# A change to a kernel

A Trainium2 kernel in raw Bass. Each change is traced through the code before it is run; then its result is given, and at the end why.

## The inputs

The reference program's inputs, by name, type and shape:

~~~text
L0_attn_x: float32 [4, 2048, 512]
L0_attn_ln_g: float32 [512]
L0_attn_ln_b: float32 [512]
L0_attn_W_qkv: float32 [512, 1536]
L0_attn_b_qkv: float32 [1536]
L0_attn_W_gate: float32 [512, 512]
L0_attn_b_gate: float32 [512]
L0_attn_W_proj: float32 [512, 512]
L0_attn_b_proj: float32 [512]
L0_ffn_U1: float32 [512, 128]
L0_ffn_V1: float32 [128, 2048]
L0_ffn_b1: float32 [2048]
L0_ffn_U2: float32 [2048, 128]
L0_ffn_V2: float32 [128, 512]
L0_ffn_b2: float32 [512]
~~~

## The kernel

This version passes the check below. Parts that the changes do not touch are left out, as marked.

~~~python
import concourse.bass as bass
from concourse import mybir
from contextlib import ExitStack
F32 = mybir.dt.float32
F32R = mybir.dt.float32r
ALU = mybir.AluOpType
ACT = mybir.ActivationFunctionType
AX = mybir.AxisListType
P = 128
BATCHES = 4
SEQ = 2048
DM = 512
HEAD = 32
DFF = 2048
RANK = 128
KT = DM // P
HPG = P // HEAD
FT = DFF // P
PAIRS = FT // 2
CHUNKS = BATCHES * SEQ // P
POSITIONS = SEQ // P
GROUP = 2 * P
GROUPS = CHUNKS // 2
EPS = 1e-5
NH = DM // HEAD
class Chunk:
    def __init__(self, p, off):
        self.p, self.off = p, off
        self.slot = off % 4
        self.half = off % 2
        m = 4 * p + off if isinstance(p, int) else None
        self.exists = m is None or 0 <= m < CHUNKS
        self.first = m is not None and m < BATCHES
        self.row = (p + off // 4) * P
    def done(self, per=1, i=1):
        return self.p * (4 * per) + (per * self.off + i)
    def dmas(self):
        return self.p * 16 + 16 * (self.off // 4 + 1)
    def turned(self):
        return self.dmas() - (16 if self.slot == 0 else 0)
class Group:
    def __init__(self, p, off):
        self.p, self.off = p, off
        g = 2 * p + off if isinstance(p, int) else None
        self.exists = g is None or 0 <= g < GROUPS
    def done(self, per=1, i=1):
        return self.p * (2 * per) + (per * self.off + i)
    def chunk(self, a):
        return Chunk(self.p, 2 * self.off + a)
def wait(eng, sem, value):
    if isinstance(value, int) and value <= 0:
        return
    eng.wait_ge(sem, value)
def is_last(p):
    return isinstance(p, int) and p == POSITIONS
def steps(step):
    for p in range(POSITIONS + 1):
        for b in range(BATCHES):
            step(p, b)
def block_kernel(nc, x, ln_g, ln_b, w_qkv, b_qkv, w_gate, b_gate, w_proj, b_proj,
                 u1, v1, b1, u2, v2, b2, x_turned, out, carry_dram, rows_dram):
    ctx = ExitStack()
    with ctx:
        def sb(name, shape, dt=F32):
            return ctx.enter_context(nc.sbuf_tensor(name, shape, dt))
        def sb_over(name, over, shape, dt):
            with nc.sbuf_tensor(name, shape, F32) as first:
                pass
            return first, sb(over, shape, dt)
        def sem(name):
            return ctx.enter_context(nc.semaphore(name))
        wx_hi, wx_lo = sb("wx_hi", [P, KT, 4, DM], F32R), sb("wx_lo", [P, KT, 4, DM], F32R)
        wp_hi, wp_lo = sb("wp_hi", [P, KT, DM], F32R), sb("wp_lo", [P, KT, DM], F32R)
        u1_hi, u1_lo = sb("u1_hi", [P, KT, RANK], F32R), sb("u1_lo", [P, KT, RANK], F32R)
# ... lines 75 to 77 left out
        GATE, KEY, QUERY, VALUE = range(4)
# ... lines 79 to 83 left out
        causal_r = sb("causal", [P, P], F32R)
        causal = causal_r[:, :].bitcast(F32)
# ... lines 86 to 96 left out
        key_hi, key_lo = sb("key_hi", [P, DM], F32R), sb("key_lo", [P, DM], F32R)
        key_sums = sb("key_sums", [P, DM])
# ... lines 99 to 108 left out
        probs = sb("probs", [P, HPG, KT * P])
        x1t_hi, x1t_lo = sb("x1t_hi", [P, KT, GROUP], F32R), sb("x1t_lo", [P, KT, GROUP], F32R)
        pt_hi, pt_lo = sb("pt_hi", [P, GROUP], F32R), sb("pt_lo", [P, GROUP], F32R)
        qt_hi, qt_lo = pt_hi, pt_lo
        SLOTS = 4
# ... lines 114 to 116 left out
        def bank(name):
            return ctx.enter_context(nc.psum_tensor(name, [P, DM], F32))
        wide = ctx.enter_context(nc.psum_tensor("wide", [P, 5 * DM], F32))
        ps_t, ps_c, ps_d, ps_b, ps_a = (wide[:, j * DM:(j + 1) * DM] for j in range(5))
        scores = wide[:, 0:HPG * DM]
# ... lines 122 to 124 left out
        ps_h = [bank("ps_h0"), bank("ps_h1")]
        ps_q = bank("ps_q")
        def state_of(c, turn=0):
            return state[:, (4 * c.p + c.off + BATCHES * (turn - 1)) % (BATCHES + 1), :, :]
        def state_cols(c):
            return ps_q[:, GROUP + c.half * KT * HEAD:GROUP + (c.half + 1) * KT * HEAD]
# ... lines 131 to 169 left out
        FIRST = 4 * KT
        early_tiles = range(FIRST, FIRST + 3)
        late_tiles = [range(FIRST + 3, FIRST + 9), range(FIRST + 9, FIRST + 12), range(FIRST + 12, len(tiles))]
        RING = 6
# ... lines 174 to 177 left out
        def stage_of(t):
            return t if t < FIRST else t % RING
        def stage(t):
            return stages[stage_of(t)]
        turned_tiles = range(FIRST, FIRST + KT)
        def tile_landed(eng, t):
            here = [u for u in range(t + 1) if stage_of(u) == stage_of(t)]
            eng.wait_ge(stage_in[stage_of(t)], sum(16 * KT if u in turned_tiles else 16 for u in here))
# ... lines 186 to 191 left out
            def load_x(c):
                if not c.exists:
                    return
                wait(sp, s["x1_steps"], Chunk(c.p, c.off - 4).done(3, 1))
                sp.dma_start(xs[:, c.slot, :], x[c.slot, bass.ds(c.row, P), :]).then_inc(x_in[c.slot], 16)
                if c.p or c.off:
                    wait(sp, s["zt_ready"], Chunk(c.p, c.off - 2).done())
                    sp.dma_start(xt[:, c.half, :, :].rearrange(flat), x_turned[c.slot, c.row // P, :, :])\
                        .then_inc(xt_in[c.slot], 16)
            def means_out(c):
                if c.exists:
                    sp.wait_ge(s["x_stats"], c.done(2, 2))
                    sp.dma_start(rows_dram[c.slot, :].rearrange("(t a) -> t a", a=1), small[:, c.slot, 2:3])\
                        .then_inc(rows_out[c.slot], 16)
            def means_in(c):
                if c.exists:
                    sp.wait_ge(rows_out[c.slot], c.turned())
                    wait(sp, s["z_ready"], Chunk(c.p, c.off - 2).done())
                    sp.dma_start(rows[:, c.half, :],
                                 rows_dram[c.slot, :].rearrange("(a t) -> a t", a=1).broadcast_to([P, P]))\
                        .then_inc(rows_in[c.slot], 16)
            def store(c):
                sp.wait_ge(s["result_ready"], c.done())
                sp.dma_start(out[c.slot, bass.ds(c.row, P), :], x1s[:, c.slot, :]).then_inc(stored[c.slot], 16)
# ... lines 216 to 270 left out
        def _(pool):
            E = nc.gpsimd
            E.memset(causal, 1.0).then_inc(s["consts_pool"], 1)
            E.memset(ident[:, :], 0.0).then_inc(s["consts_pool"], 1)
            E.memset(minus_half[:, :], -0.5).then_inc(s["consts_pool"], 1)
            E.memset(eps_col[:, :], EPS).then_inc(s["consts_pool"], 1)
            E.memset(probs[:, 0, :], 1.0).then_inc(s["consts_pool"], 1)
            pool.wait_ge(s["consts_pool"], 5)
            E.affine_select(out=causal_r[:, :], in_=causal, compare_op=ALU.is_ge, fill=0.0, base=0,
# ... lines 280 to 283 left out
            for k in range(KT):
                E.tensor_scalar(lnb_wide[:, k, :], lnb_wide[:, k, :], lnb_cols[:, k:k + 1], 0.0,
                                ALU.mult, ALU.add).then_inc(s["wide"], 1)
            def tiny(out_, a, b, op, sem_):
                E.tensor_tensor(out_, a, b, op).then_inc(sem_, 1)
            def small_stats(c):
                if not c.exists:
                    return
                var, r, done = small[:, c.slot, 3:4], small[:, c.slot, :], s["x_small"]
                pool.wait_ge(s["x_stats"], c.done(2, 2))
                wait(pool, s["value_ready"], Chunk(c.p, c.off - 4).done())
                tiny(r[:, 0:1], var, eps_col[:, :], ALU.add, done)
                pool.wait_ge(done, c.done(5, 1))
# ... lines 297 to 301 left out
                tiny(r[:, 4:5], r[:, 6:7], minus_half[:, :], ALU.pow, done)
            def center(c):
                if not c.exists:
                    return
                mine = xt[:, c.half, :, :]
                pool.wait_ge(xt_in[c.slot], c.turned())
                pool.wait_ge(rows_in[c.slot], c.turned())
                E.tensor_tensor(mine, mine, rows[:, c.half, :].unsqueeze(1).broadcast_to([P, KT, P]),
                                ALU.subtract).then_inc(s["z_ready"], 1)
            def add_bias(c):
                if c.exists:
                    pool.wait_ge(s["x_stats"], c.done(2, 1))
                    if not (c.p or c.off):
                        pool.wait_ge(s["z_ready"], c.done())
                    E.tensor_tensor(xs[:, c.slot, :], xs[:, c.slot, :], bias_proj[:, :], ALU.add)\
                        .then_inc(s["xb_ready"], 1)
# ... lines 318 to 320 left out
            pool.wait_ge(s["late_biases"], 16 * 2)
            def h_tail(g, i):
                pool.wait_ge(s["h_hi_ready"], g.done(PAIRS, i + 1))
                E.tensor_tensor(h_lo[:, i % SLOTS, :], h_full[:, i % SLOTS, :], h_hi[:, i % SLOTS, :].bitcast(F32),
                                ALU.subtract).then_inc(s["h_lo_ready"], 1)
            def step(p, b):
                n, c, d = Chunk(p, b), Chunk(p, b - 1), Chunk(p, b - 2)
                ffn = Group(p, (b - 3) // 2) if b % 2 else Group(p, (b - 4) // 2)
                pairs = range(4) if b % 2 else range(4, 8)
                if d.exists:
                    pool.wait_ge(s["z1_ready"], d.done())
                    E.tensor_tensor(x1s[:, d.slot, :], x1s[:, d.slot, :], bias_out[:, :], ALU.add)\
                        .then_inc(s["x1b_ready"], 1)
                add_bias(n)
                if ffn.exists and b % 2 == 0:
                    center(Chunk(p, b + 1))
                    if not is_last(p):
                        h_tail(ffn, pairs[0])
                if n.exists:
                    eps_wide = eps_col[:, :].broadcast_to([P, DM])
                    pool.wait_ge(s["key_steps"], n.done(3, 3))
                    E.tensor_tensor(keys[:, n.half, :], keys[:, n.half, :], eps_wide, ALU.add)\
                        .then_inc(s["key_ready"], 1)
                if b % 2 or not ffn.exists:
                    center(Chunk(p, b + 1))
                if ffn.exists and not is_last(p):
                    if b % 2:
                        h_tail(ffn, pairs[0])
                if n.exists:
                    pool.wait_ge(s["key_hi_ready"], n.done())
                    E.tensor_tensor(key_lo[:, :], keys[:, n.half, :], key_hi[:, :].bitcast(F32),
                                    ALU.subtract).then_inc(s["key_lo_ready"], 1)
                if ffn.exists and not is_last(p):
                    h_tail(ffn, pairs[1])
                    h_tail(ffn, pairs[2])
                    h_tail(ffn, pairs[3])
                if c.exists:
                    pool.wait_ge(s["x1_steps"], c.done(3, 3))
                    wait(pool, s["z1_ready"], d.done())
                    tiny(small1[:, 0:1], moments1[:, 1:2], eps_col[:, :], ALU.add, s["x1_small"])
                    pool.wait_ge(s["x1_small"], c.done(2, 1))
# ... lines 362 to 365 left out
        def _(act):
            E = nc.scalar
            act.dma_start(bias[:, GATE, :], b_gate.rearrange("(a n) -> a n", a=1).broadcast_to([P, DM]))\
                .then_inc(s["gate_bias"], 16)
            act.wait_ge(s["vectors_turned"], 1)
            E.activation(cols[:, :], ps_q[:, 0:FT + 2 * KT], ACT.Copy).then_inc(s["cols_ready"], 1)
            act.wait_ge(s["cols_ready"], 1)
            def z_head(c):
                if c.exists:
                    if c.p or c.off:
                        act.wait_ge(s["z_ready"], c.done())
                        act.wait_ge(s["value_done"], Chunk(c.p, c.off - 1).done())
                        turned = xt[:, c.half, :, :].rearrange(flat)
                    else:
                        act.wait_ge(s["tz_done"], c.done())
                        turned = ps_t[:, :]
                    E.activation(zt_hi[:, :, :].rearrange(flat), turned, ACT.Copy).then_inc(s["zt_hi_ready"], 1)
            def tile_heads(ts):
                for t in ts:
                    _, hi, _, k, _ = tiles[t]
                    tile_landed(act, t)
                    scale = 1.0 if k is None else g_cols[:, k:k + 1]
                    E.activation(hi, stage(t), ACT.Copy, scale=scale).then_inc(s["stage_hi"], 1)
            tile_heads(range(KT))
            z_head(Chunk(0, 0))
# ... lines 391 to 398 left out
            act.dma_start(bias_out[:, :], b2.rearrange("(a n) -> a n", a=1).broadcast_to([P, DM]))\
                .then_inc(s["late_biases"], 16)
            def gelu(g, i):
                act.wait_ge(s["h_done"], g.done(PAIRS, i + 1))
                for a in range(2):
                    last = E.activation(h_full[:, i % SLOTS, a * GROUP:(a + 1) * GROUP],
                                        ps_h[i % 2][:, a * GROUP:(a + 1) * GROUP], ACT.Gelu_apprx_tanh,
                                        bias=b1_cols[:, 2 * i + a:2 * i + a + 1])
                last.then_inc(s["h_full_ready"], 1)
            def step(p, b):
                n, c, d = Chunk(p, b), Chunk(p, b - 1), Chunk(p, b - 2)
# ... lines 410 to 426 left out
                if c.exists:
                    act.wait_ge(s["tk_done"], c.done())
                    E.activation(key_t[:, :, :].rearrange(flat), ps_t[:, :], ACT.Copy)\
                        .then_inc(s["key_t_ready"], 1)
                if b % 2 and ffn.exists:
                    act.wait_ge(s["p_done"], ffn.done())
                    E.activation(pt_hi[:, :], ps_c[:, 0:GROUP], ACT.Copy).then_inc(s["pt_hi_ready"], 1)
                if ffn.exists and b % 2 == 0:
                    gelu(ffn, pairs[0])
                if ffn.exists and b % 2:
                    gelu(ffn, pairs[0])
                if ffn.exists:
                    gelu(ffn, pairs[1])
                if n.exists:
                    act.wait_ge(s["key_ready"], n.done())
                    E.activation(key_hi[:, :], keys[:, n.half, :], ACT.Copy).then_inc(s["key_hi_ready"], 1)
                if ffn.exists:
                    gelu(ffn, pairs[2])
                    gelu(ffn, pairs[3])
                if c.exists:
                    act.wait_ge(s["ot_done"], c.done())
                    E.activation(ot_hi[:, :, :], out_cols, ACT.Copy)\
                        .then_inc(s["ot_hi_ready"], 1)
                z_head(Chunk(p, b + 1))
                if ffn.exists:
                    if b % 2 == 0:
                        act.wait_ge(s["qacc_done"], ffn.done())
                        E.activation(qt_hi[:, :], ps_q[:, 0:GROUP], ACT.Copy).then_inc(s["qt_hi_ready"], 1)
                if isinstance(p, int) and 4 * p + b < 3:
                    tile_heads(late_tiles[b])
            steps(step)
        @block.vector
        def _(dve):
            E = nc.vector
            def x_stats_wait(c):
                if c.exists:
                    dve.wait_ge(x_in[c.slot], c.dmas())
                    before = Chunk(c.p, c.off - 4)
                    wait(dve, s["x_small"], before.done(5, 5))
                    if before.exists:
                        wait(dve, rows_out[c.slot], before.turned())
            def x_stats(c):
                if c.exists:
                    E.bn_stats(stats[:, c.slot, :], xs[:, c.slot, :]).then_inc(s["x_stats"], 1)
            def x_moments(c):
                if c.exists:
                    E.bn_aggr(small[:, c.slot, 2:4], stats[:, c.slot, :]).then_inc(s["x_stats"], 1)
            E.memset(state[:, :, :, :].rearrange("p b k n -> p (b k n)"), 0.0).then_inc(s["state_zero"], 1)
            def first_stats(m):
                x_stats_wait(Chunk(0, m))
                x_stats(Chunk(0, m))
                dve.wait_ge(s["x_stats"], 2 * m + 1)
                x_moments(Chunk(0, m))
            first_stats(0)
            dve.wait_ge(s["x_stats"], 2)
            E.tensor_scalar(zs[:, :], xs[:, 0, :], small[:, 0, 2:3], None, ALU.subtract).then_inc(s["z_ready"], 1)
            dve.wait_ge(s["cols_ready"], 1)
            def z_tail(c):
                if c.exists:
                    dve.wait_ge(s["zt_hi_ready"], c.done())
                    turned = xt[:, c.half, :, :].rearrange(flat) if c.p or c.off else ps_t[:, :]
                    E.tensor_tensor(zt_lo[:, :, :].rearrange(flat), turned,
                                    zt_hi[:, :, :].rearrange(flat).bitcast(F32), ALU.subtract)\
                        .then_inc(s["zt_ready"], 1)
            def tile_tails(ts):
                for t in ts:
                    _, hi, lo, k, _ = tiles[t]
                    dve.wait_ge(s["stage_hi"], t + 1)
                    if k is None:
                        E.tensor_tensor(lo, stage(t), hi.bitcast(F32), ALU.subtract)\
                            .then_inc(s["stage_lo"], 1)
                    else:
                        E.scalar_tensor_tensor(out=lo, in0=stage(t), scalar=g_cols[:, k:k + 1],
                                               in1=hi.bitcast(F32), op0=ALU.mult, op1=ALU.subtract)\
                            .then_inc(s["stage_lo"], 1)
            tile_tails(range(KT))
            z_tail(Chunk(0, 0))
# ... lines 504 to 506 left out
            def add_rows(i):
                dve.wait_ge(s["biases"], 16 * 3)
                dve.wait_ge(s["stage_bias"], KT * (i + 1))
                mine = bias[:, bias_order[i], :]
                E.tensor_tensor(mine, bias_banks[i][:, :], mine, ALU.add).then_inc(s["bias_ready"], 1)
                dve.wait_ge(s["bias_ready"], i + 1)
            def squared_relu(n, done, chain, ps, group, dst, between=lambda: None):
                dve.wait_ge(done, n.done())
                E.scalar_tensor_tensor(out=dst, in0=ps[:, :], scalar=small[:, n.slot, 4:5],
                                       in1=bias[:, group, :], op0=ALU.mult, op1=ALU.add).then_inc(chain, 1)
                dve.wait_ge(chain, n.done(3, 1))
                E.scalar_tensor_tensor(out=dst, in0=dst, scalar=gate_scale[:, 1:2], in1=gate[:, :],
                                       op0=ALU.mult, op1=ALU.mult).then_inc(chain, 1)
                between()
                dve.wait_ge(chain, n.done(3, 2))
                E.scalar_tensor_tensor(out=dst, in0=dst, scalar=0.0, in1=dst, op0=ALU.max, op1=ALU.mult)\
                    .then_inc(chain, 1)
            def h_head(g, i, tail=False):
                dve.wait_ge(s["h_full_ready"], g.done(PAIRS, i + 1))
                E.tensor_copy(h_hi[:, i % SLOTS, :], h_full[:, i % SLOTS, :]).then_inc(s["h_hi_ready"], 1)
                if tail:
                    dve.wait_ge(s["h_hi_ready"], g.done(PAIRS, i + 1))
                    dve.wait_ge(s["h_lo_ready"], g.done(PAIRS, i))
                    E.tensor_tensor(h_lo[:, i % SLOTS, :], h_full[:, i % SLOTS, :], h_hi[:, i % SLOTS, :].bitcast(F32),
                                    ALU.subtract).then_inc(s["h_lo_ready"], 1)
            def step(p, b):
                n, c, d = Chunk(p, b), Chunk(p, b - 1), Chunk(p, b - 2)
# ... lines 534 to 536 left out
                def x1t_tail():
                    if d.exists:
                        dve.wait_ge(s["x1t_hi_ready"], d.done())
                        part = slice(d.half * P, (d.half + 1) * P)
                        E.tensor_tensor(x1t_lo[:, :, part], ps_t[:, :].rearrange("p (k n) -> p k n", k=KT),
                                        x1t_hi[:, :, part].bitcast(F32), ALU.subtract).then_inc(s["x1t_ready"], 1)
                if n.exists:
                    dve.wait_ge(s["gate_done"], n.done())
# ... lines 545 to 563 left out
                if b % 2:
                    g = Group(p, (b - 5) // 2)
                    for a in range(2):
                        if g.exists:
# ... lines 568 to 571 left out
                            E.tensor_tensor(x1s[:, r.slot, :], ps[:, :], x1s[:, r.slot, :], ALU.add)\
                                .then_inc(s["result_ready"], 1)
                if n.exists:
                    if c.exists:
                        dve.wait_ge(s["tq_done"], c.done())
                    else:
                        add_rows(1)
                    squared_relu(n, s["query_done"], s["query_steps"], ps_b, QUERY, queries[:, :])
                if b % 2 and ffn.exists:
                    dve.wait_ge(s["pt_hi_ready"], ffn.done())
                    E.tensor_tensor(pt_lo[:, :], ps_c[:, 0:GROUP], pt_hi[:, :].bitcast(F32), ALU.subtract)\
                        .then_inc(s["pt_ready"], 1)
                ahead = Chunk(p, b + 2)
                x_stats_wait(ahead)
                x_stats(ahead)
                if ahead.exists:
                    dve.wait_ge(s["x_stats"], ahead.done(2, 1))
                x_moments(ahead)
                if ffn.exists and b % 2 == 0:
                    h_head(ffn, pairs[0], finishing)
                if n.exists:
                    if not c.exists:
                        add_rows(2)
                    dve.wait_ge(s["value_done"], n.done())
                    E.scalar_tensor_tensor(out=values[:, n.half, :], in0=ps_a[:, :],
                                           scalar=small[:, n.slot, 4:5], in1=bias[:, VALUE, :],
                                           op0=ALU.mult, op1=ALU.add).then_inc(s["value_ready"], 1)
                if isinstance(p, int) and 4 * p + b == 0:
                    tile_tails(early_tiles)
                if ffn.exists and b % 2:
                    h_head(ffn, pairs[0], finishing)
                if c.exists:
                    dve.wait_ge(s["scores_done"], c.done())
                    blocks = HPG * KT
                    E.tensor_tensor(probs[:, :, :].rearrange("p j (k t) -> p (j k) t", k=KT),
                                    scores.rearrange("p (g t) -> p g t", g=blocks),
                                    causal.unsqueeze(1).broadcast_to([P, blocks, P]), ALU.mult)\
                        .then_inc(s["probs_ready"], 1)
                if ffn.exists:
                    h_head(ffn, pairs[1], finishing)
                if c.exists:
                    dve.wait_ge(s["state_done"], c.done())
                    E.tensor_tensor(state_of(c, 1).rearrange(flat), state_cols(c), state_of(c).rearrange(flat),
                                    ALU.add).then_inc(s["state_ready"], 1)
                if ffn.exists:
                    h_head(ffn, pairs[2], finishing)
                if c.exists:
                    dve.wait_ge(s["ot_hi_ready"], c.done())
                    E.tensor_tensor(ot_lo[:, :, :], out_cols, ot_hi[:, :, :].bitcast(F32), ALU.subtract)\
                        .then_inc(s["ot_ready"], 1)
                z_tail(Chunk(p, b + 1))
                if ffn.exists:
                    h_head(ffn, pairs[3], finishing)
                if n.exists:
                    den_steps = s["den_steps"]
                    dve.wait_ge(s["sums_done"], n.done())
                    if c.exists:
                        dve.wait_ge(carry_out[c.slot], c.dmas())
                    if n.first:
                        E.tensor_copy(key_sums[:, :], ps_h[0][:, :]).then_inc(den_steps, 1)
                    else:
                        dve.wait_ge(s["carry_in"], Chunk(n.p, n.off - 4).done(16, 16))
                        E.tensor_tensor(key_sums[:, :], ps_h[0][:, :], key_sums[:, :], ALU.add).then_inc(den_steps, 1)
                    dve.wait_ge(den_steps, n.done(6, 1))
                    dve.wait_ge(s["query_steps"], n.done(3, 3))
                    E.scalar_tensor_tensor(out=gate[:, :], in0=queries[:, :], scalar=EPS, in1=key_sums[:, :],
                                           op0=ALU.add, op1=ALU.mult).then_inc(den_steps, 1)
                    dve.wait_ge(den_steps, n.done(6, 2))
                    E.tensor_reduce(den[:, 0, :], gate[:, :].rearrange("p (h d) -> p h d", d=HEAD), AX.X,
                                    ALU.add).then_inc(den_steps, 1)
                    dve.wait_ge(den_steps, n.done(6, 3))
                    E.tensor_scalar(den[:, 1, :], den[:, 0, :], EPS, None, ALU.add).then_inc(den_steps, 1)
                    dve.wait_ge(den_steps, n.done(6, 4))
                    E.reciprocal(den[:, 2, :], den[:, 1, :]).then_inc(den_steps, 1)
                    dve.wait_ge(den_steps, n.done(6, 5))
                    by_head = queries[:, :].rearrange("p (h d) -> p h d", d=HEAD)
                    E.scalar_tensor_tensor(out=by_head, in0=by_head, scalar=EPS,
                                           in1=den[:, 2, :].unsqueeze(2).broadcast_to([P, NH, HEAD]),
                                           op0=ALU.add, op1=ALU.mult).then_inc(den_steps, 1)
                if c.exists:
                    dve.wait_ge(s["y_done"], c.done())
# ... lines 653 to 660 left out
                    dve.wait_ge(s["x1_steps"], c.done(3, 2))
                    wait(dve, s["x1_small"], d.done(2, 2))
                    E.bn_aggr(moments1[:, :], stats1[:, :]).then_inc(s["x1_steps"], 1)
                    dve.wait_ge(s["x1_small"], c.done(2, 2))
# ... lines 665 to 668 left out
                    E.tensor_scalar(zs[:, :], x1s[:, c.slot, :], moments1[:, 0:1], small1[:, 1:2],
                                    ALU.subtract, ALU.mult).then_inc(s["z1_ready"], 1)
                if ffn.exists and b % 2 == 0:
                    dve.wait_ge(s["qt_hi_ready"], ffn.done())
# ... lines 673 to 678 left out
        def _(pe):
            E = nc.tensor
            def product(ps, weights, moving, start=True, stop=True):
                last = len(weights) - 1
                for i, ((wh, wl), (mh, ml)) in enumerate(zip(weights, moving)):
                    E.matmul(ps, wh, mh, start=start and i == 0, stop=False)
                    E.matmul(ps, wh, ml, start=False, stop=False)
                    mm = E.matmul(ps, wl, mh, start=False, stop=stop and i == last)
                return mm
            def transpose4(src, done):
                for k in range(KT):
                    mm = E.transpose(ps_t[:, k * P:(k + 1) * P], src[:, k * P:(k + 1) * P], ident[:, :])
                mm.then_inc(done, 1)
            def project(group, ps, done):
                product(ps[:, :], [(zt_hi[:, k, :], zt_lo[:, k, :]) for k in range(KT)],
                        [(wx_hi[:, k, group, :], wx_lo[:, k, group, :]) for k in range(KT)]).then_inc(done, 1)
# ... lines 695 to 697 left out
            E.transpose(ps_q[:, 0:rows], vector_rows, ident[0:rows, 0:rows]).then_inc(s["vectors_turned"], 1)
            def bias_products(i):
                if i == 0:
                    pe.wait_ge(s["wide"], KT)
                for t in with_bias[KT * i:KT * (i + 1)]:
                    k = tiles[t][3]
                    tile_landed(pe, t)
                    E.matmul(bias_banks[i][:, :], lnb_wide[:, k, :], stage(t), start=k == 0, stop=k == KT - 1)\
                        .then_inc(s["stage_bias"], 1)
            pe.wait_ge(s["z_ready"], 1)
            transpose4(zs, s["tz_done"])
            def h_pair(g, i):
                if i == 0:
                    pe.wait_ge(s["pt_ready"], g.done())
                if i >= 2:
                    pe.wait_ge(s["h_full_ready"], g.done(PAIRS, i - 1))
                else:
                    wait(pe, s["h_full_ready"], Group(g.p, g.off - 1).done(PAIRS, PAIRS - 1 + i))
                for a in range(2):
                    j = 2 * i + a
                    mm = product(ps_h[i % 2][:, a * GROUP:(a + 1) * GROUP], [(v1_hi[:, j, :], v1_lo[:, j, :])],
                                 [(pt_hi[:, :], pt_lo[:, :])])
                mm.then_inc(s["h_done"], 1)
            def q_pair(g, i):
                pe.wait_ge(s["h_lo_ready"], g.done(PAIRS, i + 1))
                if i == 0:
                    wait(pe, s["qt_ready"], Group(g.p, g.off - 1).done())
                cols = [slice(a * GROUP, (a + 1) * GROUP) for a in range(2)]
                mm = product(ps_q[:, 0:GROUP], [(u2_hi[:, 2 * i + a, :], u2_lo[:, 2 * i + a, :]) for a in range(2)],
                             [(h_hi[:, i % SLOTS, q], h_lo[:, i % SLOTS, q]) for q in cols],
                             start=i == 0, stop=i == PAIRS - 1)
                if i == PAIRS - 1:
                    mm.then_inc(s["qacc_done"], 1)
            def step(p, b):
                n, c, d = Chunk(p, b), Chunk(p, b - 1), Chunk(p, b - 2)
                ffn = Group(p, (b - 3) // 2) if b % 2 else Group(p, (b - 4) // 2)
                result = Group(p, (b - 5) // 2) if b % 2 else None
                pairs = range(4) if b % 2 else range(4, 8)
                if n.exists:
                    pe.wait_ge(s["zt_ready"], n.done())
                    if not c.exists:
                        pe.wait_ge(s["stage_lo"], KT)
                    project(GATE, ps_b, s["gate_done"])
                    if not c.exists:
                        bias_products(0)
                        pe.wait_ge(s["stage_lo"], 2 * KT)
                if c.exists:
                    pe.wait_ge(s["den_steps"], c.done(6, 6))
                    if d.exists:
                        pe.wait_ge(s["probs_ready"], d.done())
                    transpose4(queries, s["tq_done"])
                if n.exists:
# ... lines 750 to 752 left out
                    if not c.exists:
                        bias_products(1)
                        pe.wait_ge(s["stage_lo"], 3 * KT)
                if d.exists:
                    pe.wait_ge(s["z1_ready"], d.done())
                    if c.exists:
                        pe.wait_ge(s["query_t_ready"], c.done())
                    else:
                        pe.wait_ge(s["probs_ready"], d.done())
                    transpose4(zs, s["tx_done"])
                if result is not None and result.exists:
                    pe.wait_ge(s["qt_ready"], result.done())
                    for a in range(2):
                        cols = slice(a * P, (a + 1) * P)
# ... lines 767 to 777 left out
                    pe.wait_ge(s["key_ready"], c.done())
                    transpose4(keys[:, c.half, :], s["tk_done"])
                if b % 2 and ffn.exists:
                    if isinstance(p, int) and p == 0:
                        pe.wait_ge(s["stage_lo"], len(tiles))
                    pe.wait_ge(s["x1t_ready"], d.done())
                    if result.exists:
                        pe.wait_ge(s["result_ready"], result.chunk(0).done())
                    product(ps_c[:, 0:GROUP], [(u1_hi[:, k, :], u1_lo[:, k, :]) for k in range(KT)],
                            [(x1t_hi[:, k, :], x1t_lo[:, k, :]) for k in range(KT)]).then_inc(s["p_done"], 1)
                if ffn.exists and c.exists:
                    pe.wait_ge(s["den_steps"], c.done(6, 1))
                if ffn.exists and b % 2 == 0:
                    h_pair(ffn, pairs[0])
                if n.exists:
                    if not c.exists:
                        bias_products(2)
                        pe.wait_ge(s["stage_lo"], FIRST)
                    pe.wait_ge(s["key_steps"], n.done(3, 1))
                    project(VALUE, ps_a, s["value_done"])
                if ffn.exists and b % 2:
                    h_pair(ffn, pairs[0])
                if ffn.exists:
                    h_pair(ffn, pairs[1])
                if c.exists:
                    if n.exists:
                        pe.wait_ge(s["query_steps"], n.done(3, 1))
                    pe.wait_ge(s["key_t_ready"], c.done())
                    if result is not None and result.exists:
                        pe.wait_ge(s["result_ready"], result.chunk(1).done())
                    if b % 2 and ffn.exists:
                        pe.wait_ge(s["pt_ready"], ffn.done())
                    for ft in range(KT):
                        for j in range(HPG):
                            rows = slice(HEAD * j, HEAD * (j + 1))
                            mm = E.matmul(ps_scores[j][:, ft * P:(ft + 1) * P], key_t[rows, ft, :],
                                          query_t[rows, ft, :], start=True, stop=True,
                                          tile_position=(HEAD * j, 0))
                    mm.then_inc(s["scores_done"], 1)
                if ffn.exists:
                    h_pair(ffn, pairs[2])
                    h_pair(ffn, pairs[3])
                    q_pair(ffn, pairs[0])
                if c.exists:
                    for ft in range(KT):
                        for j in range(HPG):
                            cols = slice(ft * P + HEAD * j, ft * P + HEAD * (j + 1))
                            mm = E.matmul(state_cols(c)[HEAD * j:HEAD * (j + 1), ft * HEAD:(ft + 1) * HEAD],
                                          keys[:, c.half, cols], values[:, c.half, cols],
                                          start=not ffn.exists and ft == 0, stop=True,
                                          tile_position=(0, HEAD * j), skip_group_check=True)
                    mm.then_inc(s["state_done"], 1)
                    if n.exists:
                        pe.wait_ge(s["value_ready"], n.done())
                    elif d.exists:
                        pe.wait_ge(s["x1_steps"], d.done(3, 1))
                    pe.wait_ge(s["probs_ready"], c.done())
                    if not c.first:
                        pe.wait_ge(s["state_ready"], Chunk(c.p, c.off - 4).done())
                        for ft in range(KT):
                            for j in range(HPG):
# ... lines 839 to 846 left out
                                          values[:, c.half, h * HEAD:(h + 1) * HEAD],
                                          probs[:, j, ft * P:(ft + 1) * P],
                                          start=c.first, stop=True,
                                          tile_position=(0, HEAD * ft), skip_group_check=True)
                    mm.then_inc(s["ot_done"], 1)
                if ffn.exists:
                    if c.exists:
                        pe.wait_ge(s["state_ready"], c.done())
                    q_pair(ffn, pairs[1])
                if n.exists:
                    if ffn.exists:
                        pe.wait_ge(s["h_full_ready"], ffn.done(PAIRS, pairs[2] + 1))
                    else:
                        pe.wait_ge(s["value_ready"], n.done())
                        if c.exists:
                            pe.wait_ge(s["den_steps"], c.done(6, 1))
                    pe.wait_ge(s["key_lo_ready"], n.done())
                    E.matmul(ps_h[0][:, :], causal_r[:, :], key_hi[:, :], start=True, stop=False)
                    E.matmul(ps_h[0][:, :], causal_r[:, :], key_lo[:, :], start=False, stop=True)\
                        .then_inc(s["sums_done"], 1)
                if c.exists:
                    if c.first:
                        pe.wait_ge(s["stage_lo"], FIRST + KT)
                    pe.wait_ge(s["ot_ready"], c.done())
                    product(ps_a[:, :], [(ot_hi[:, k, :], ot_lo[:, k, :]) for k in range(KT)],
                            [(wp_hi[:, k, :], wp_lo[:, k, :]) for k in range(KT)]).then_inc(s["y_done"], 1)
                if ffn.exists:
                    q_pair(ffn, pairs[2])
                    q_pair(ffn, pairs[3])
            steps(step)
_INS = ['L0_attn_x', 'L0_attn_ln_g', 'L0_attn_ln_b', 'L0_attn_W_qkv', 'L0_attn_b_qkv', 'L0_attn_W_gate',
        'L0_attn_b_gate', 'L0_attn_W_proj', 'L0_attn_b_proj', 'L0_ffn_U1', 'L0_ffn_V1', 'L0_ffn_b1',
        'L0_ffn_U2', 'L0_ffn_V2', 'L0_ffn_b2']
def kernel(**inputs):
    import numpy as _np
# ... lines 882 to 886 left out
    for name in _INS:
        a = _np.ascontiguousarray(inputs[name])
        arrays[name] = a
        args.append(nc.dram_tensor(name, a.shape, _mybir.dt.from_np(a.dtype), kind="ExternalInput").ap())
    x = arrays["L0_attn_x"].reshape(BATCHES, POSITIONS, P, KT, P)
    arrays["x_turned"] = _np.ascontiguousarray(x.transpose(0, 1, 4, 3, 2)).reshape(BATCHES, POSITIONS, P, DM)
    args.append(nc.dram_tensor("x_turned", (BATCHES, POSITIONS, P, DM), _mybir.dt.float32, kind="ExternalInput").ap())
    out = nc.dram_tensor("out", (BATCHES, SEQ, DM), _mybir.dt.float32, kind="ExternalOutput").ap()
    carry_dram = nc.dram_tensor("carry_rows", (BATCHES, DM), _mybir.dt.float32, kind="Internal").ap()
    rows_dram = nc.dram_tensor("turned_rows", (BATCHES, P), _mybir.dt.float32, kind="Internal").ap()
# ... lines 897 to 900 left out
~~~

## The check

Each version is built for the chip and then run in the instruction-level simulator with its race detector on. The run must end, and the outputs must be finite and agree with the reference within bounds. A version can fail by a data race, a semaphore race, a deadlock, NaN or inf, wrong values, a read of memory that it has not written, or a refusal by the build. The simulator fills memory that was never written with NaN and refuses most reads of bytes that still belong to an earlier tile.

## Change 1, to the kernel above

~~~diff
--- before.py
+++ after.py
@@ -332,25 +332,18 @@
                     E.tensor_tensor(x1s[:, d.slot, :], x1s[:, d.slot, :], bias_out[:, :], ALU.add)\
                         .then_inc(s["x1b_ready"], 1)
                 add_bias(n)
-                if ffn.exists and b % 2 == 0:
-                    center(Chunk(p, b + 1))
-                    if not is_last(p):
-                        h_tail(ffn, pairs[0])
                 if n.exists:
                     eps_wide = eps_col[:, :].broadcast_to([P, DM])
                     pool.wait_ge(s["key_steps"], n.done(3, 3))
                     E.tensor_tensor(keys[:, n.half, :], keys[:, n.half, :], eps_wide, ALU.add)\
                         .then_inc(s["key_ready"], 1)
-                if b % 2 or not ffn.exists:
-                    center(Chunk(p, b + 1))
-                if ffn.exists and not is_last(p):
-                    if b % 2:
-                        h_tail(ffn, pairs[0])
                 if n.exists:
                     pool.wait_ge(s["key_hi_ready"], n.done())
                     E.tensor_tensor(key_lo[:, :], keys[:, n.half, :], key_hi[:, :].bitcast(F32),
                                     ALU.subtract).then_inc(s["key_lo_ready"], 1)
+                center(Chunk(p, b + 1))
                 if ffn.exists and not is_last(p):
+                    h_tail(ffn, pairs[0])
                     h_tail(ffn, pairs[1])
                     h_tail(ffn, pairs[2])
                     h_tail(ffn, pairs[3])
@@ -430,25 +423,24 @@
                         .then_inc(s["key_t_ready"], 1)
                 if b % 2 and ffn.exists:
                     act.wait_ge(s["p_done"], ffn.done())
-                    E.activation(pt_hi[:, :], ps_c[:, 0:GROUP], ACT.Copy).then_inc(s["pt_hi_ready"], 1)
+                    E.activation(pt_hi[:, :], ps_h[1][:, 0:GROUP], ACT.Copy).then_inc(s["pt_hi_ready"], 1)
                 if ffn.exists and b % 2 == 0:
                     gelu(ffn, pairs[0])
-                if ffn.exists and b % 2:
-                    gelu(ffn, pairs[0])
-                if ffn.exists:
-                    gelu(ffn, pairs[1])
                 if n.exists:
                     act.wait_ge(s["key_ready"], n.done())
                     E.activation(key_hi[:, :], keys[:, n.half, :], ACT.Copy).then_inc(s["key_hi_ready"], 1)
                 if ffn.exists:
-                    gelu(ffn, pairs[2])
-                    gelu(ffn, pairs[3])
+                    gelu(ffn, pairs[0 if b % 2 else 1])
                 if c.exists:
                     act.wait_ge(s["ot_done"], c.done())
                     E.activation(ot_hi[:, :, :], out_cols, ACT.Copy)\
                         .then_inc(s["ot_hi_ready"], 1)
                 z_head(Chunk(p, b + 1))
                 if ffn.exists:
+                    if b % 2:
+                        gelu(ffn, pairs[1])
+                    gelu(ffn, pairs[2])
+                    gelu(ffn, pairs[3])
                     if b % 2 == 0:
                         act.wait_ge(s["qacc_done"], ffn.done())
                         E.activation(qt_hi[:, :], ps_q[:, 0:GROUP], ACT.Copy).then_inc(s["qt_hi_ready"], 1)
@@ -579,16 +571,15 @@
                     squared_relu(n, s["query_done"], s["query_steps"], ps_b, QUERY, queries[:, :])
                 if b % 2 and ffn.exists:
                     dve.wait_ge(s["pt_hi_ready"], ffn.done())
-                    E.tensor_tensor(pt_lo[:, :], ps_c[:, 0:GROUP], pt_hi[:, :].bitcast(F32), ALU.subtract)\
+                    E.tensor_tensor(pt_lo[:, :], ps_h[1][:, 0:GROUP], pt_hi[:, :].bitcast(F32), ALU.subtract)\
                         .then_inc(s["pt_ready"], 1)
-                ahead = Chunk(p, b + 2)
-                x_stats_wait(ahead)
-                x_stats(ahead)
-                if ahead.exists:
-                    dve.wait_ge(s["x_stats"], ahead.done(2, 1))
-                x_moments(ahead)
-                if ffn.exists and b % 2 == 0:
-                    h_head(ffn, pairs[0], finishing)
+                if c.exists:
+                    dve.wait_ge(s["scores_done"], c.done())
+                    blocks = HPG * KT
+                    E.tensor_tensor(probs[:, :, :].rearrange("p j (k t) -> p (j k) t", k=KT),
+                                    scores.rearrange("p (g t) -> p g t", g=blocks),
+                                    causal.unsqueeze(1).broadcast_to([P, blocks, P]), ALU.mult)\
+                        .then_inc(s["probs_ready"], 1)
                 if n.exists:
                     if not c.exists:
                         add_rows(2)
@@ -598,29 +589,26 @@
                                            op0=ALU.mult, op1=ALU.add).then_inc(s["value_ready"], 1)
                 if isinstance(p, int) and 4 * p + b == 0:
                     tile_tails(early_tiles)
-                if ffn.exists and b % 2:
-                    h_head(ffn, pairs[0], finishing)
-                if c.exists:
-                    dve.wait_ge(s["scores_done"], c.done())
-                    blocks = HPG * KT
-                    E.tensor_tensor(probs[:, :, :].rearrange("p j (k t) -> p (j k) t", k=KT),
-                                    scores.rearrange("p (g t) -> p g t", g=blocks),
-                                    causal.unsqueeze(1).broadcast_to([P, blocks, P]), ALU.mult)\
-                        .then_inc(s["probs_ready"], 1)
-                if ffn.exists:
-                    h_head(ffn, pairs[1], finishing)
+                ahead = Chunk(p, b + 2)
+                x_stats_wait(ahead)
+                x_stats(ahead)
+                if ahead.exists:
+                    dve.wait_ge(s["x_stats"], ahead.done(2, 1))
+                x_moments(ahead)
                 if c.exists:
                     dve.wait_ge(s["state_done"], c.done())
                     E.tensor_tensor(state_of(c, 1).rearrange(flat), state_cols(c), state_of(c).rearrange(flat),
                                     ALU.add).then_inc(s["state_ready"], 1)
                 if ffn.exists:
-                    h_head(ffn, pairs[2], finishing)
+                    h_head(ffn, pairs[0], finishing)
                 if c.exists:
                     dve.wait_ge(s["ot_hi_ready"], c.done())
                     E.tensor_tensor(ot_lo[:, :, :], out_cols, ot_hi[:, :, :].bitcast(F32), ALU.subtract)\
                         .then_inc(s["ot_ready"], 1)
                 z_tail(Chunk(p, b + 1))
                 if ffn.exists:
+                    h_head(ffn, pairs[1], finishing)
+                    h_head(ffn, pairs[2], finishing)
                     h_head(ffn, pairs[3], finishing)
                 if n.exists:
                     den_steps = s["den_steps"]
@@ -628,10 +616,10 @@
                     if c.exists:
                         dve.wait_ge(carry_out[c.slot], c.dmas())
                     if n.first:
-                        E.tensor_copy(key_sums[:, :], ps_h[0][:, :]).then_inc(den_steps, 1)
+                        E.tensor_copy(key_sums[:, :], ps_b[:, :]).then_inc(den_steps, 1)
                     else:
                         dve.wait_ge(s["carry_in"], Chunk(n.p, n.off - 4).done(16, 16))
-                        E.tensor_tensor(key_sums[:, :], ps_h[0][:, :], key_sums[:, :], ALU.add).then_inc(den_steps, 1)
+                        E.tensor_tensor(key_sums[:, :], ps_b[:, :], key_sums[:, :], ALU.add).then_inc(den_steps, 1)
                     dve.wait_ge(den_steps, n.done(6, 1))
                     dve.wait_ge(s["query_steps"], n.done(3, 3))
                     E.scalar_tensor_tensor(out=gate[:, :], in0=queries[:, :], scalar=EPS, in1=key_sums[:, :],
@@ -735,7 +723,9 @@
                 pairs = range(4) if b % 2 else range(4, 8)
                 if n.exists:
                     pe.wait_ge(s["zt_ready"], n.done())
-                    if not c.exists:
+                    if c.exists:
+                        pe.wait_ge(s["den_steps"], c.done(6, 1))
+                    else:
                         pe.wait_ge(s["stage_lo"], KT)
                     project(GATE, ps_b, s["gate_done"])
                     if not c.exists:
@@ -781,32 +771,19 @@
                     if isinstance(p, int) and p == 0:
                         pe.wait_ge(s["stage_lo"], len(tiles))
                     pe.wait_ge(s["x1t_ready"], d.done())
-                    if result.exists:
-                        pe.wait_ge(s["result_ready"], result.chunk(0).done())
-                    product(ps_c[:, 0:GROUP], [(u1_hi[:, k, :], u1_lo[:, k, :]) for k in range(KT)],
+                    wait(pe, s["h_full_ready"], Group(ffn.p, ffn.off - 1).done(PAIRS, PAIRS))
+                    product(ps_h[1][:, 0:GROUP], [(u1_hi[:, k, :], u1_lo[:, k, :]) for k in range(KT)],
                             [(x1t_hi[:, k, :], x1t_lo[:, k, :]) for k in range(KT)]).then_inc(s["p_done"], 1)
-                if ffn.exists and c.exists:
-                    pe.wait_ge(s["den_steps"], c.done(6, 1))
                 if ffn.exists and b % 2 == 0:
                     h_pair(ffn, pairs[0])
-                if n.exists:
-                    if not c.exists:
-                        bias_products(2)
-                        pe.wait_ge(s["stage_lo"], FIRST)
-                    pe.wait_ge(s["key_steps"], n.done(3, 1))
-                    project(VALUE, ps_a, s["value_done"])
-                if ffn.exists and b % 2:
-                    h_pair(ffn, pairs[0])
-                if ffn.exists:
-                    h_pair(ffn, pairs[1])
                 if c.exists:
                     if n.exists:
                         pe.wait_ge(s["query_steps"], n.done(3, 1))
+                    else:
+                        pe.wait_ge(s["den_steps"], c.done(6, 1))
                     pe.wait_ge(s["key_t_ready"], c.done())
                     if result is not None and result.exists:
                         pe.wait_ge(s["result_ready"], result.chunk(1).done())
-                    if b % 2 and ffn.exists:
-                        pe.wait_ge(s["pt_ready"], ffn.done())
                     for ft in range(KT):
                         for j in range(HPG):
                             rows = slice(HEAD * j, HEAD * (j + 1))
@@ -814,17 +791,22 @@
                                           query_t[rows, ft, :], start=True, stop=True,
                                           tile_position=(HEAD * j, 0))
                     mm.then_inc(s["scores_done"], 1)
+                if n.exists:
+                    if not c.exists:
+                        bias_products(2)
+                        pe.wait_ge(s["stage_lo"], FIRST)
+                    pe.wait_ge(s["key_steps"], n.done(3, 1))
+                    project(VALUE, ps_a, s["value_done"])
                 if ffn.exists:
-                    h_pair(ffn, pairs[2])
-                    h_pair(ffn, pairs[3])
-                    q_pair(ffn, pairs[0])
-                if c.exists:
+                    h_pair(ffn, pairs[0 if b % 2 else 1])
+                if c.exists:
+                    pe.wait_ge(s["value_ready"], c.done())
                     for ft in range(KT):
                         for j in range(HPG):
                             cols = slice(ft * P + HEAD * j, ft * P + HEAD * (j + 1))
                             mm = E.matmul(state_cols(c)[HEAD * j:HEAD * (j + 1), ft * HEAD:(ft + 1) * HEAD],
                                           keys[:, c.half, cols], values[:, c.half, cols],
-                                          start=not ffn.exists and ft == 0, stop=True,
+                                          start=ft == 0 and (b % 2 == 1 or not ffn.exists), stop=True,
                                           tile_position=(0, HEAD * j), skip_group_check=True)
                     mm.then_inc(s["state_done"], 1)
                     if n.exists:
@@ -850,20 +832,18 @@
                                           tile_position=(0, HEAD * ft), skip_group_check=True)
                     mm.then_inc(s["ot_done"], 1)
                 if ffn.exists:
+                    if b % 2:
+                        h_pair(ffn, pairs[1])
+                    h_pair(ffn, pairs[2])
+                if n.exists:
                     if c.exists:
-                        pe.wait_ge(s["state_ready"], c.done())
-                    q_pair(ffn, pairs[1])
-                if n.exists:
-                    if ffn.exists:
-                        pe.wait_ge(s["h_full_ready"], ffn.done(PAIRS, pairs[2] + 1))
-                    else:
-                        pe.wait_ge(s["value_ready"], n.done())
-                        if c.exists:
-                            pe.wait_ge(s["den_steps"], c.done(6, 1))
+                        pe.wait_ge(s["ot_ready"], c.done())
                     pe.wait_ge(s["key_lo_ready"], n.done())
-                    E.matmul(ps_h[0][:, :], causal_r[:, :], key_hi[:, :], start=True, stop=False)
-                    E.matmul(ps_h[0][:, :], causal_r[:, :], key_lo[:, :], start=False, stop=True)\
+                    E.matmul(ps_b[:, :], causal_r[:, :], key_hi[:, :], start=True, stop=False)
+                    E.matmul(ps_b[:, :], causal_r[:, :], key_lo[:, :], start=False, stop=True)\
                         .then_inc(s["sums_done"], 1)
+                if ffn.exists:
+                    h_pair(ffn, pairs[3])
                 if c.exists:
                     if c.first:
                         pe.wait_ge(s["stage_lo"], FIRST + KT)
@@ -871,8 +851,10 @@
                     product(ps_a[:, :], [(ot_hi[:, k, :], ot_lo[:, k, :]) for k in range(KT)],
                             [(wp_hi[:, k, :], wp_lo[:, k, :]) for k in range(KT)]).then_inc(s["y_done"], 1)
                 if ffn.exists:
-                    q_pair(ffn, pairs[2])
-                    q_pair(ffn, pairs[3])
+                    if c.exists:
+                        pe.wait_ge(s["state_ready"], c.done())
+                    for i in pairs:
+                        q_pair(ffn, i)
             steps(step)
 _INS = ['L0_attn_x', 'L0_attn_ln_g', 'L0_attn_ln_b', 'L0_attn_W_qkv', 'L0_attn_b_qkv', 'L0_attn_W_gate',
         'L0_attn_b_gate', 'L0_attn_W_proj', 'L0_attn_b_proj', 'L0_ffn_U1', 'L0_ffn_V1', 'L0_ffn_b1',
~~~

### Trace

1. The hunks in order.
- Pool step: one `center(Chunk(p, b + 1))` after `key_lo`; `h_tail(pairs[0])` joins the other three. Touches xt, h_lo, `z_ready`, `h_lo_ready`.
- Act: `pt_hi` is read from `ps_h[1]` instead of `ps_c`; `gelu` calls move past `key_hi` and `z_head`. Touches ps_h, h_full.
- DVE: `pt_lo` reads `ps_h[1]`; `probs` moves before `values`; `x_stats(ahead)` moves after `values`; `h_head` calls move later.
- DVE: `key_sums` reads `ps_b` instead of `ps_h[0]`.
- PE: the gate projection waits `den_steps` c.done(6, 1).
- PE: `p_done` product goes to `ps_h[1][:, 0:GROUP]` behind a `h_full_ready` wait; the common `den_steps` wait goes; VALUE moves behind the scores; `pt_ready` before the scores goes.
- PE: state matmuls wait `value_ready` c and take a new `start`.
- PE: key sums go to `ps_b`; waits on `h_full_ready`, `value_ready` n and `den_steps` leave, `ot_ready` c enters only if c exists. All `q_pair` calls go to the end.

2. Banks. `wide` gives ps_t 0, ps_c 1, ps_d 2, ps_b 3, ps_a 4. `scores` covers banks 0 to 3. The three separate tensors follow: ps_h0, ps_h1 and ps_q. `ps_scores`, `out_cols` and `bias_banks` are defined in lines left out. The new operands have legal memories: PE writes PSUM, ScalarE and VectorE read it, with one PSUM tensor input each.

3. Does the P product in ps_h1 meet a live H tile? At p=0, b=3, ffn is Group(0, 0). The new wait is Group(0, -1).done(8, 8) = 0 + (-8 + 8) = 0, so it is skipped with no earlier group. At b=5 in effect (p=1, b=1), ffn is Group(1, -1); its predecessor's done(8, 8) is 16 - 16 + 8 = 8, the eight gelus of group 0. Pair 7, the last in ps_h1, is therefore read. `h_pair(0)` waits `pt_ready`, and `h_pair(1)`, which overwrites ps_h1, comes behind it on the same queue. DVE waits `pt_hi_ready` before its read, so both reads end before `pt_ready`. Closed.

4. Do the moved gelus and h_pairs cycle? Odd b: PE runs pair 0, state, ot, pair 1, pair 2. Pair 2 waits for gelu 0, which Act runs after `key_hi`, needing only `key_ready`. The sums wait `ot_ready` and `key_lo_ready`. Pair 3 waits for gelu 1, which follows `z_head(b + 1)`. That needs `z_ready` from Pool, which runs `center` after `key_lo`, and `value_done` n, already issued. DVE reaches `h_head(pairs[3])` before `sums_done`, and PE issues pair 3 without any later DVE work. Even b: pair 7 waits for gelu 5, which Act runs before `ot_hi`. No cycle is seen in these lines.

5. Are the h rings safe? Slot i % 4 of h_full is rewritten in the next step after `h_done`, and PE issues that after `q_pair` waited `h_lo_ready` for the old tile. Both Pool's read and DVE's read are behind it. Closed by `pe.wait_ge(s["h_lo_ready"], g.done(PAIRS, i + 1))`.

6. State flags in ps_q. PSUM in the Trainium skill states that a first matmul clears bits over the bank and the written quadrants, not data. Odd b: state for half 0 is issued before `q_pair(0)`, with start at ft == 0 on each 32-partition quadrant; ft 1 to 3 find clear bits. `q_pair(0)` then clears again. Even b: state for half 1 has start False while ffn exists, its bits are clear, and it overwrites. The open q sum at columns 0:256 is not cleared. The old q accumulator is read before the odd step's state: `result` is ffn.off - 1 and PE waits `qt_ready` for it. Closed.

7. Scores in banks 0 to 3 with n: PE waits `query_steps` n.done(3, 1), so DVE has read Q from ps_b. Without n it waits `den_steps` c.done(6, 1), the earlier sums' read. Then `probs_ready` c is waited before the ot products, so sums written to ps_b later in that step come after both reads. Gate of the next step waits `den_steps` c.done(6, 1). For every step where c exists the chain on ps_b holds.

8. Step p=0, b=0: n = Chunk(0, 0) exists, c = Chunk(0, -1) has m = -1 and does not. What orders the sums behind DVE's read of Q in ps_b? The read is the first instruction of `squared_relu(n, s["query_done"], s["query_steps"], ps_b, QUERY, queries[:, :])`, and raises `query_steps` to 1. The wait on it stands inside `if c.exists:` before the scores, so it is skipped. The `ot_ready` wait is skipped as well. The removed branch had `pe.wait_ge(s["value_ready"], n.done())`, and DVE raises `value_ready` after the Q read; that wait is gone.

9. Other routes for step 8, one by one.
- VALUE waits `key_steps` n.done(3, 1) = 1. The Q relu is called after the left-out part of DVE's step; `queries` and `keys` use separate chains, so `key_steps` can tell of Q only if the key relu followed it. No key relu is printed after it, so it sits in the left-out lines before.
- `pe.wait_ge(s["stage_lo"], FIRST)` asks for 16. After the Q read, the printed tails are `early_tiles` (16 to 18), which follow the V relu; V's `value_done` needs the PE to have passed 16. So the sixteenth increment is not behind V, and nothing printed between Q and V raises `stage_lo`. It is earlier than the Q read.
- `key_lo_ready` 1 comes from Pool after `key_hi_ready` 1, from Act after `key_ready` 1, from Pool after `key_steps` 3. Pool's step up to there is printed and never waits on `query_steps`, `value_ready` or `x_moments`. `center` now comes after it.
- `bias_products(2)` has waits on `tile_landed` alone, which are DMA semaphores.
Act's step has lines 410 to 426 left out before `key_hi`; they are not guessed at. No printed line gives the order.

10. The two accesses then are PE's `E.matmul(ps_b[:, :], causal_r[:, :], key_hi[:, :], start=True, ...)` writing bank 3, and DVE's `scalar_tensor_tensor` with `in0=ps[:, :]` reading bank 3, all partitions. PE queue order covers only Q's write. Engines run independently and order comes through semaphores alone, as the Trainium skill's architecture page says; PSUM also raises a collision when a TensorE write meets a VectorE read of one bank and quadrant. In time, Pool, Act and Pool must run three 512-column instructions after `key_steps` 3, so the read probably comes earlier, yet that is duration and not a wait. Values would likely be right; the pair is unordered.

11. Remaining moves. `probs` of c before `values` of n: `scores_done` c is issued after the ot products of the previous chunk, so the old probs are consumed. `values[:, n.half]` was last read by ot of n - 2, before `value_done` n. `x_stats` for b + 2 keeps its waits. At p = 16, b = 0, c is chunk 63, `value_ready` is long met, and `h_head` does the tails itself.

12. Weighing. The riskiest steady-state moves, ps_h1 and ps_q, close by `h_full_ready` and `qt_ready`. The bank 3 overwrite closes in all steps but the first, where both substitutes for the removed `value_ready` wait are conditional on c. The forecast is a data race on ps_b between the Q read and the first key sums, with doubt left for Act's unseen lines.

Verdict before the run: it fails with a data race (chance of passing: 22 in 100).

### Result

The version failed with a data race.

~~~text
PsumBankConflict: PSUM bank conflict (core 0): PE WRITE(wide) and the earlier DVE READ(wide) both use PSUM bank 3, partitions 0-31, and nothing orders them: the earlier instruction is DVE instruction #32 and engine PE is only synchronized with DVE instructions through #30.
Prior Instruction I-5231 : DVE TensorScalarPtr wait:S[query_done]>=1 out=[dt.float32@queries_set:[[512, 128], [1, 512]]] in=[dt.float32@wide_set+1536:[[2560, 128], [1, 512]], dt.float32@small_set+4:[[32, 128], [1, 1]], dt.float32@bias_set+1024:[[2048, 128], [1, 512]]] op0=AluOpType.mult reverse0=False op1=AluOpType.add reverse1=False apply_transpose=False is_tensor_scalar_addr=False is_scalar_tensor_tensor=True is_tensor_tensor_scan=False negate_second_output=False  update:S[query_steps]++1
Current Instruction I-10464 :  PE Matmult wait:S[key_lo_ready]>=1 out=[dt.float32@wide_set+1536:[[2560, 128], [1, 512]]] in=[dt.float32r@key_hi_set:[[512, 128], [1, 512]], dt.float32r@causal_set:[[128, 128], [1, 128]]] start_tensor_calc=True stop_tensor_calc=False tile_size=(128, 128) tile_position=(0, 0) 
~~~

## Trying a fix

Steps 8 to 10 found it. I-5231, DVE instruction #32, is the Q read of ps_b (wide column 1536, bank 3) that raises `query_steps`; I-10464 is chunk 0's first key-sum matmul, with PE synchronized only through #30. The repair must supply a `query_steps` wait when c does not exist.

~~~diff
--- before.py
+++ after.py
@@ -839,4 +839,6 @@
                     if c.exists:
                         pe.wait_ge(s["ot_ready"], c.done())
+                    else:
+                        pe.wait_ge(s["query_steps"], n.done(3, 1))
                     pe.wait_ge(s["key_lo_ready"], n.done())
                     E.matmul(ps_b[:, :], causal_r[:, :], key_hi[:, :], start=True, stop=False)
~~~

At p=0, b=0 the wait asks for 1, which the Q read raises itself, so the sums follow it. PE has issued Q and `bias_products(1)` by then, and DVE needs no key sums before that read, so no cycle arises. Later steps have their wait before the scores. A second fault could still sit behind this early stop, most likely where the moved work meets left-out lines; the printed ps_h1 and ps_q chains hold when recounted. Chance of passing: 88 in 100.

The patched version passed the check.

The run confirms the cure; the patched version was not run on a chip. The `else:` adds order at p=0, b=0 alone and keeps the moved sums. What it gives up is any overlap of the first sums with the Q read. "must supply a `query_steps` wait" is too strong: the removed `value_ready` wait would also order the pair. "PE has issued Q" rests on left-out lines 767 to 777, and the passing run bears it out.

## Why change 1 failed

The deciding rule is in the Trainium skill's PSUM page: TensorE and VectorE accesses to one bank and quadrant need ordering. Before the change the sums went to `ps_h[0]`, and the first step's `value_ready` wait, raised after the Q read, would have ordered the pair as well. On a chip an overlap raises `PSUM_COLLISION`, and the colliding read mostly gets wrong data; this version was not run there.

The trace in hindsight. Steps 8 to 10 decided it: the Q read, the skipped guards and the exact pair were named, and the message confirms them. Step 9 calls DVE's V read a relu; the printed line only multiplies and adds. It left Act's lines 410 to 426 open; the result shows that nothing in them ordered PE behind the read. Step 11's claim that `h_head` does the last tails rests on `finishing`, which is not printed; the patched version keeps that code and passes. Step 10's timing argument was not run, and it omits the V projection that PE also issues before the sums.

To carry over. When a product moves to another PSUM bank, list that bank's last reader for the first trip too, and check that at least one wait that orders the new write behind it still runs there, and is not inside a condition, such as `if c.exists:`, that is false.
